# A change to a kernel

A Trainium2 kernel in Tile for eight cores. Each change is traced through the code before it is run; then its result is given, and at the end why.

## The inputs

From the reference program:

~~~python
kernel_name = 'mk_adj_preln_d1_adj_256_281715'
_drawn_inputs = setup_float32
def setup_float32(seed: int = 0):
    np.random.seed(seed)
    _w = jnp.asarray
    def _rec_inputs():
        import jax
        import jax.numpy as jnp
        _gk = jax.random.key(0)
        x = -0.0005207 + 1.001 * jax.random.normal(jax.random.fold_in(_gk, 1), (8192, 256), jnp.float32)
        _a = jax.random.bernoulli(jax.random.fold_in(_gk, 2), 0.00195312, (8192, 8192))
        _a = jnp.logical_or(_a, jnp.eye(8192, dtype=bool))
        _af = _a.astype(jnp.float32)
        adj = _af
        return x, adj
    x, adj = _rec_inputs()
    def _L0_gnn_setup():
        import jax, jax.numpy as jnp
        import numpy as np
        N = 8192
        F = 256
        NEG_INF = -9000000000000000.0
        ALPHA = 0.2
        THRESH = 1e-06
        key = jax.random.key(0)
        k1, k2, k3, k4 = jax.random.split(key, 4)
        x = jax.random.normal(k1, (N, F), jnp.float32)
        h0 = jax.random.normal(k2, (N, F), jnp.float32)
        limit = float(np.sqrt(6.0 / (2 * F + 1)) * 1.414)
        a = jax.random.uniform(k3, (2 * F, 1), jnp.float32, -limit, limit)
        temp = jnp.zeros((5,), jnp.float32)
        adj = jax.random.bernoulli(k4, 0.005, (N, N)).astype(jnp.float32)
        adj = jnp.maximum(adj, jnp.eye(N, dtype=jnp.float32))
        return {'x': x, 'h0': h0, 'a': a, 'temp': temp, 'adj': adj, 'l': 1}
    _L0_gnn_all = _L0_gnn_setup()
    _L0_gnn_in = {k: v for k, v in _L0_gnn_all.items() if k in ('h0', 'a', 'temp', )}
    del _L0_gnn_all
    return {
        "x": x,
        "adj": adj,
        "L0_gnn_h0": _L0_gnn_in["h0"],
        "L0_gnn_a": _L0_gnn_in["a"],
        "L0_gnn_temp": _L0_gnn_in["temp"],
    }
def setup_float32(seed=0):
    import zlib
    import numpy as np
    out = dict(_drawn_inputs(seed))
    spreads = {'L0_gnn_temp': (0.0, 0.8)}
    factors = {}
    for name, (base, spread) in spreads.items():
        noise = np.random.default_rng([zlib.crc32(name.encode()), seed]).standard_normal(out[name].shape)
        drawn = base * np.exp(spread * noise) if base else spread * noise
        out[name] = jnp.asarray(drawn.astype(out[name].dtype))
    for name, factor in factors.items():
        out[name] = (out[name] * factor).astype(out[name].dtype)
    return out
def setup_inputs():
    return {k: jnp.asarray(v).astype(jnp.bfloat16) for k, v in setup_float32(0).items()}
~~~

## The kernel

This version passes the check below.

~~~python
import math
import concourse.tile as tile
from concourse import bass, mybir
F32 = mybir.dt.float32
BF = mybir.dt.bfloat16
I16 = mybir.dt.int16
I32 = mybir.dt.int32
A = mybir.AluOpType
AF = mybir.ActivationFunctionType
AX = mybir.AxisListType
P = 128
F = 256
T = 8
R = 8
C = 64
HW = 258
EPS = 1e-5
THRESH = 1e-6
CLAMP = 20.0
LSC = -53.0 * math.log(2.0)
ND = 3
NSTEP = 8
def input_shard_spec():
    rows = ("core_a", "core_b", "hbm")
    return {
        "x": (rows, None),
        "adj": (rows, None),
        "L0_gnn_h0": (rows, None),
    }
def kernel(tc: tile.TileContext, ins: dict, outs: list) -> None:
    nc = tc.nc
    x, adj, h0, a_in, temp = (
        ins["x"], ins["adj"], ins["L0_gnn_h0"], ins["L0_gnn_a"], ins["L0_gnn_temp"])
    out = outs[0]
    groups = [list(range(8))]
    with tc.sbuf_pool(name="wp", bufs=1) as wp, tc.sbuf_pool(name="cp", bufs=1) as cp, \
            tc.sbuf_pool(name="hp", bufs=1) as hp:
        W = [wp.tile([P, 8, T * P], BF, name=f"W{s}") for s in range(NSTEP)]
        rbc = cp.tile([P, T * P], BF, name="rbc")
        ident = cp.tile([P, P], F32, name="ident")
        identb = cp.tile([P, P], BF, name="identb")
        onec = cp.tile([P, 1], F32, name="onec")
        onesb = cp.tile([P, 32], BF, name="onesb")
        pack = cp.tile([P, 16], BF, name="pack")
        sel = cp.tile([P, 4], F32, name="sel")
        avec = cp.tile([P, C], F32, name="avec")
        bvec = cp.tile([P, C], F32, name="bvec")
        msgf = cp.tile([P, T * HW // 2], F32, name="msgf")
        coe = cp.tile([P, 8], F32, name="coe")
        kk = cp.tile([P, 8], F32, name="kk")
        inv = cp.tile([P, T], F32, name="inv")
        rs = cp.tile([P, T], F32, name="rs")
        cst = cp.tile([P, 4], F32, name="cst")
        msg = msgf[:].bitcast(BF)
        hv = msg.rearrange("p (t d) -> p t d", d=HW)
        hallf = hp.tile([P, R, T * HW // 2], F32, name="hallf")
        hall = hallf[:].bitcast(BF)
        def hslice(c):
            return hall[:, c // T, (c % T) * HW:(c % T) * HW + 257]
        def chunk_f32(q):
            return hallf[:, 2 * q:2 * q + 2, :].rearrange("p a b -> p (a b)").rearrange("p (r f) -> p r f", r=R)
        with tc.sbuf_pool(name="natd", bufs=5) as natd, tc.sbuf_pool(name="natp", bufs=3) as natp, \
                tc.psum_pool(name="trp", bufs=3) as trp, tc.psum_pool(name="pkp", bufs=1) as pkp:
            nats = {}
            def load(t, s):
                pool = natd if t < ND else natp
                n = pool.tile([P, 1024], BF, name="nd" if t < ND else "np")
                nc.sync.dma_start(out=n[:], in_=adj[t * P:(t + 1) * P, s * 1024:(s + 1) * 1024])
                nats[t, s] = n
            def mask(t, s, eng):
                n = nats[t, s]
                if t < ND:
                    nc.vector.tensor_scalar(n[:], n[:], 0.0, 1.9921875, op0=A.is_gt, op1=A.mult)
                elif eng == "act":
                    nc.scalar.activation(n[:], n[:].bitcast(I16), AF.Sigmoid, scale=100.0, bias=cst[:, 2:3])
                else:
                    nc.vector.tensor_scalar(n[:], n[:], 0.0, None, op0=A.is_gt)
            with tc.sbuf_pool(name="s0", bufs=1) as s0:
                xs = s0.tile([P, T, F], BF, name="xs")
                xv = x.rearrange("(t p) d -> p t d", p=P)
                nc.sync.dma_start(out=xs[:, 0:4, :], in_=xv[:, 0:4, :])
                nc.scalar.dma_start(out=xs[:, 4:8, :], in_=xv[:, 4:8, :])
                abc = s0.tile([P, 2 * F], BF, name="abc")
                nc.scalar.dma_start(out=abc[:], in_=a_in.rearrange("k o -> o k").partition_broadcast(P))
                tb = s0.tile([P, 5], BF, name="tb")
                nc.scalar.dma_start(out=tb[:], in_=temp.rearrange("(o k) -> o k", o=1).partition_broadcast(P))
                for t in range(ND):
                    load(t, 0)
                for t in range(2):
                    load(t, 1)
                ones = s0.tile([P, P], F32, name="ones")
                nc.gpsimd.memset(ones[:], 1.0)
                nc.gpsimd.affine_select(out=ident[:], in_=ones[:], compare_op=A.is_equal, fill=0.0,
                                        base=0, pattern=[[-1, P]], channel_multiplier=1)
                nc.gpsimd.tensor_copy(identb[:], ident[:])
                nc.gpsimd.memset(cst[:, 0:1], LSC)
                nc.gpsimd.memset(cst[:, 1:2], EPS)
                nc.gpsimd.memset(cst[:, 2:3], -50.0)
                nc.gpsimd.memset(hv[:, :, F:F + 2], 1.0)
                nc.gpsimd.memset(onec[:], 0.5 / 32.0)
                nc.gpsimd.memset(onesb[:], 1.0)
                nc.gpsimd.memset(sel[:], 0.0)
                for g in range(ND):
                    nc.gpsimd.memset(sel[32 * g:32 * g + 32, g:g + 1], 0.5 / 32.0)
                pv = s0.tile([P, 8, 16], F32, name="pv")
                pk0 = s0.tile([P, 8, 16], F32, name="pk0")
                for k in range(8):
                    nc.gpsimd.memset(pv[:, k, :], float(2 ** k))
                nc.gpsimd.affine_select(out=pk0[:], in_=pv[:], compare_op=A.is_equal, fill=0.0,
                                        base=0, pattern=[[-16, 8], [-1, 16]], channel_multiplier=1)
                st = s0.tile([P, T, 6], F32, name="st")
                mv = s0.tile([P, T, 2], F32, name="mv")
                lv = s0.tile([P, T], F32, name="lv")
                rstd = s0.tile([P, T], F32, name="rstd")
                nb = s0.tile([P, T], F32, name="nb")
                f1 = s0.tile([P, T], F32, name="f1")
                f2own = s0.tile([P, T], F32, name="f2own")
                junk = s0.tile([P, F], F32, name="junk")
                for hf in range(2):
                    ts = slice(4 * hf, 4 * hf + 4)
                    for t in range(4 * hf, 4 * hf + 4):
                        nc.vector.bn_stats(st[:, t, :], xs[:, t, :])
                        nc.vector.bn_aggr(mv[:, t, :], st[:, t, :])
                    nc.scalar.activation(lv[:, ts], mv[:, ts, 1], AF.Ln, bias=cst[:, 1:2])
                    nc.scalar.activation(rstd[:, ts], lv[:, ts], AF.Exp, scale=-0.5)
                    nc.vector.scalar_tensor_tensor(out=nb[:, ts], in0=mv[:, ts, 0], scalar=-1.0, in1=rstd[:, ts],
                                                   op0=A.mult, op1=A.mult)
                    for t in range(4 * hf, 4 * hf + 4):
                        nc.scalar.activation(hv[:, t, 0:F], xs[:, t, :], AF.Relu, bias=nb[:, t:t + 1], scale=rstd[:, t:t + 1])
                for t in range(T):
                    nc.vector.scalar_tensor_tensor(out=junk[:], in0=hv[:, t, 0:F], scalar=1.0, in1=abc[:, F:2 * F],
                                                   op0=A.mult, op1=A.mult, accum_out=f2own[:, t:t + 1])
                f2tp = pkp.tile([P, P], F32, name="pk")
                nc.tensor.transpose(f2tp[0:8, :], f2own[:], ident[:])
                f2t = s0.tile([8, P], F32, name="f2t")
                nc.vector.tensor_copy(f2t[:], f2tp[0:8, :])
                f2all = s0.tile([C, P], F32, name="f2all")
                with tc.collective(replica_groups=groups, shared_outs=[hallf[:], f2all[:]], sems=2) as cc:
                    i1 = cc.remote_dma_broadcast_einops(f2all[:], f2t[:], remote_sem=cc.sems[1], repeat="R t p -> S (R t) p")
                    i0 = cc.remote_dma_broadcast_einops(hallf[:], msgf[:], remote_sem=cc.sems[0], repeat="R p f -> S p R f")
                    cc.wait_inc(cc.sems[1], i1, acquire=[f2all[:]])
                    cc.wait_inc(cc.sems[0], i0, acquire=[hallf[:]])
                for t in range(T):
                    nc.vector.scalar_tensor_tensor(out=junk[:], in0=hv[:, t, 0:F], scalar=1.0, in1=abc[:, 0:F],
                                                   op0=A.mult, op1=A.mult, accum_out=f1[:, t:t + 1])
                f1c = s0.tile([P, T], F32, name="f1c")
                nc.vector.tensor_scalar(f1c[:], f1[:], 0.8, CLAMP, op0=A.mult, op1=A.min)
                nc.vector.tensor_scalar(f1c[:], f1c[:], -CLAMP, None, op0=A.max)
                for hf in range(2):
                    psf = trp.tile([P, 512], F32, name="tr")
                    for t in range(4):
                        tt = hf * 4 + t
                        nc.tensor.matmul(psf[:, t * P:(t + 1) * P], lhsT=f1c[:, tt:tt + 1].to_broadcast([P, P]), rhs=ident[:],
                                         start=True, stop=True)
                    nc.scalar.activation(rbc[:, hf * 512:(hf + 1) * 512], psf[:], AF.Exp)
                e = s0.tile([P, 5], F32, name="e")
                nc.scalar.activation(e[:], tb[:], AF.Exp, scale=-1.0)
                with nc.allow_low_precision("exact powers of two"):
                    nc.vector.tensor_reduce(out=pack[:], in_=pk0[:].rearrange("p k n -> p n k"), axis=AX.X, op=A.add)
                for t in range(ND):
                    mask(t, 0, "dve")
                f2p = pkp.tile([P, P], F32, name="pk")
                nc.tensor.transpose(f2p[:, 0:C], f2all[:], ident[0:C, 0:C])
                nc.scalar.activation(avec[:], f2p[:, 0:C], AF.Exp, bias=cst[:, 0:1])
                nc.scalar.activation(bvec[:], f2p[:, 0:C], AF.Exp, bias=cst[:, 0:1], scale=0.2)
                nc.vector.tensor_scalar(e[:], e[:], 1.0, None, op0=A.add)
                nc.vector.reciprocal(coe[:, 0:5], e[:])
                om = s0.tile([P, 5], F32, name="om")
                nc.vector.tensor_scalar(om[:], coe[:, 0:5], -1.0, 1.0, op0=A.mult, op1=A.add)
                nc.vector.tensor_copy(kk[:, 0:1], om[:, 2:3])
                nc.vector.tensor_tensor(kk[:, 1:2], om[:, 1:2], coe[:, 0:1], op=A.mult)
                nc.vector.tensor_tensor(kk[:, 2:3], om[:, 1:2], om[:, 0:1], op=A.mult)
                nc.vector.tensor_scalar(kk[:, 3:4], coe[:, 3:4], -1.0, None, op0=A.mult)
            with tc.sbuf_pool(name="w2p", bufs=4) as w2p, tc.sbuf_pool(name="pkip", bufs=3) as pkip, \
                    tc.sbuf_pool(name="s1b", bufs=1) as s1b, \
                    tc.psum_pool(name="accp", bufs=3) as accp, tc.psum_pool(name="sqp", bufs=1) as sqp:
                pkis = {}
                def pack_piece(t, s):
                    if s == 0:
                        pkis[t] = pkip.tile([P, C, 16], I16, name="pki")
                    n = nats.pop((t, s))
                    pk = pkp.tile([P, P], F32, name="pk")
                    for c in range(8):
                        nc.tensor.matmul(pk[:, c * 16:(c + 1) * 16], lhsT=n[:, c * P:(c + 1) * P], rhs=pack[:],
                                         start=True, stop=True)
                    nc.scalar.copy(pkis[t][:, s * 8:(s + 1) * 8, :], pk[:].rearrange("p (c k) -> p c k", k=16))
                def square(t, s, eng):
                    w2 = w2p.tile([P, 8, P], BF, name="w2")
                    w = W[s][:, :, t * P:(t + 1) * P]
                    if eng == "act":
                        nc.scalar.activation(w2[:], w, AF.Square)
                    else:
                        nc.gpsimd.tensor_tensor(w2[:], w, w, op=A.mult)
                    return w2
                def l1(t, s, acc):
                    for c in range(8):
                        nc.tensor.matmul(acc[:, 0:257], lhsT=W[s][:, c, t * P:(t + 1) * P], rhs=hslice(s * 8 + c),
                                         start=(s == 0 and c == 0), stop=(s == NSTEP - 1 and c == 7))
                def epilogue(t, acc, ssum):
                    iv = inv[:, t:t + 1]
                    nc.vector.reciprocal(iv, acc[:, 256:257])
                    rst = rs[:, t:t + 1]
                    t1 = s1b.tile([P, 4], F32, name="t1")
                    nc.vector.tensor_tensor(t1[:, 0:1], iv, iv, op=A.mult)
                    nc.vector.tensor_tensor(rst, ssum, t1[:, 0:1], op=A.mult)
                    nc.vector.tensor_tensor(t1[:, 1:2], kk[:, 0:1], rst, op=A.subtract)
                    ft = s1b.tile([P, F], F32, name="ft")
                    nc.scalar.activation(ft[:], hv[:, t, 0:F], AF.Copy, scale=t1[:, 1:2])
                    nc.vector.scalar_tensor_tensor(out=ft[:], in0=acc[:, 0:F], scalar=iv, in1=ft[:], op0=A.mult, op1=A.add)
                    cl = s1b.tile([P, F], F32, name="cl")
                    nc.vector.tensor_scalar(cl[:], ft[:], THRESH, -THRESH, op0=A.min, op1=A.max)
                    nc.gpsimd.tensor_tensor(hv[:, t, 0:F], ft[:], cl[:], op=A.subtract)
                def sqsum(sq, rhs):
                    sqs = s1b.tile([P, 512], F32, name="sqs")
                    nc.scalar.copy(sqs[:], sq[:])
                    ssum = pkp.tile([P, P], F32, name="pk")
                    n = rhs.shape[-1]
                    for k in range(4):
                        nc.tensor.matmul(ssum[:, 0:n], lhsT=sqs[:, k * P:(k + 1) * P], rhs=rhs, start=(k == 0), stop=(k == 3))
                    return ssum
                accs = [accp.tile([P, 512], F32, name="acc") for _ in range(ND)]
                sq = sqp.tile([P, 512], F32, name="sq")
                nc.vector.memset(sq[96:128, :], 0.0)
                def sqmm1(s, w2s):
                    for j in range(2):
                        for t in range(ND):
                            nc.tensor.matmul(sq[32 * t:32 * t + 32, :], lhsT=onesb[:], rhs=w2s[t][:, 4 * j:4 * j + 4, :],
                                             start=(s == 0 and j == 0), stop=(s == NSTEP - 1 and j == 1),
                                             tile_position=(0, 32 * t))
                nextload = [(t, s) for s in range(1, NSTEP) for t in range(ND)][2:]
                prev = None
                plist = [(t, s) for t in range(ND, 6) for s in range(NSTEP)]
                for s in range(NSTEP):
                    for c in range(8):
                        cc_ = s * 8 + c
                        nc.vector.tensor_scalar(W[s][:, c, :], rbc[:], avec[:, cc_:cc_ + 1], bvec[:, cc_:cc_ + 1],
                                                op0=A.mult, op1=A.max)
                    mine = plist[3 * s:3 * s + 3]
                    for ts in mine:
                        load(*ts)
                    w2s = []
                    for t in range(ND):
                        n = nats.pop((t, s))
                        tr = trp.tile([P, 1024], BF, name="tr")
                        for c in range(8):
                            nc.tensor.transpose(tr[:, c * P:(c + 1) * P], n[:, c * P:(c + 1) * P], identb[:])
                        w = W[s][:].bitcast(I32)[:, :, t * 64:(t + 1) * 64]
                        nc.vector.tensor_tensor(w, tr[:].bitcast(I32).rearrange("p (c i) -> p c i", i=64), w, op=A.bitwise_and)
                        if s + 1 < NSTEP:
                            mask(t, s + 1, "dve") if (t, s + 1) in nats else None
                        if nextload:
                            load(*nextload.pop(0))
                    if s + 1 < NSTEP:
                        mask(2, s + 1, "dve")
                    for t in range(ND):
                        w2s.append(square(t, s, "pool" if t == 0 or (t == 1 and s % 2) else "act"))
                        if t < len(mine):
                            mask(*mine[t], "act")
                    if prev is not None:
                        for t in range(ND):
                            l1(t, s - 1, accs[t])
                        sqmm1(s - 1, prev)
                    prev = w2s
                    for ts in mine:
                        pack_piece(*ts)
                for t in range(ND):
                    l1(t, NSTEP - 1, accs[t])
                sqmm1(NSTEP - 1, prev)
                def unpack_mult(t, b):
                    mb = s1b.tile([P, 16, P], I16, name="mb")
                    for k in range(8):
                        nc.vector.tensor_scalar(mb[:, :, k * 16:(k + 1) * 16], pkis[t][:, b * 16:(b + 1) * 16, :], 1 << k, None,
                                                op0=A.bitwise_and)
                    for g in range(2):
                        w = W[2 * b + g][:, :, t * P:(t + 1) * P]
                        nc.vector.tensor_tensor(w, mb[:, g * 8:(g + 1) * 8, :], w, op=A.mult)
                plist = [(t, s) for t in range(6, T) for s in range(NSTEP)]
                first_ep = True
                for t in range(ND, T):
                    acc = accp.tile([P, 512], F32, name="acc")
                    sqt = None
                    pw = None
                    for b in range(4):
                        mine = plist[:1]
                        plist = plist[1:]
                        for ts in mine:
                            load(*ts)
                        unpack_mult(t, b)
                        w2s = [square(t, 2 * b, "act"), square(t, 2 * b + 1, "pool" if t < T - 1 else "act")]
                        for ts in mine:
                            mask(*ts, "act")
                        if first_ep:
                            first_ep = False
                            ssum = sqsum(sq, sel[:, 0:ND])
                            for tt in range(ND):
                                epilogue(tt, accs[tt], ssum[:, tt:tt + 1])
                        if b == 0:
                            sqt = sqp.tile([P, 512], F32, name="sq")
                        for s in (2 * b, 2 * b + 1):
                            l1(t, s, acc)
                        for g in range(4):
                            nc.tensor.matmul(sqt[32 * g:32 * g + 32, :], lhsT=onesb[:], rhs=w2s[g // 2][:, (g % 2) * 4:(g % 2) * 4 + 4, :],
                                             start=(b == 0), stop=(b == 3), tile_position=(0, 32 * g))
                        for ts in mine:
                            pack_piece(*ts)
                        if t == T - 1 and b == 0:
                            with tc.collective(replica_groups=groups, shared_outs=[chunk_f32(0)], sems=1) as cc:
                                i0 = cc.remote_dma_broadcast_einops(chunk_f32(0), msgf[:, 0:HW], remote_sem=cc.sems[0],
                                                                    repeat="R p f -> S p R f")
                                cc.wait_inc(cc.sems[0], i0, acquire=[chunk_f32(0)])
                    ssum = sqsum(sqt, onec[:, 0:1])
                    epilogue(t, acc, ssum[:, 0:1])
        with tc.sbuf_pool(name="s2", bufs=1) as s2, tc.sbuf_pool(name="s2b", bufs=2) as s2b, \
                tc.sbuf_pool(name="s3", bufs=2) as s3, tc.psum_pool(name="ac2", bufs=1) as ac2:
            xo = s2.tile([P, T, F], BF, name="xo")
            nc.scalar.dma_start(out=xo[:], in_=x.rearrange("(t p) d -> p t d", p=P))
            h0s = s2.tile([P, T, F], BF, name="h0s")
            nc.scalar.dma_start(out=h0s[:], in_=h0.rearrange("(t p) d -> p t d", p=P))
            rest = hallf[:, 2:8, :]
            with tc.collective(replica_groups=groups, shared_outs=[rest], sems=3) as cc:
                incs = []
                for q in range(1, 4):
                    incs.append(cc.remote_dma_broadcast_einops(chunk_f32(q), msgf[:, q * HW:(q + 1) * HW], remote_sem=cc.sems[q - 1],
                                                               repeat="R p f -> S p R f"))
                for q in range(1, 4):
                    cc.wait_inc(cc.sems[q - 1], incs[q - 1], acquire=[chunk_f32(q)])
            outown = s2.tile([P, T, F // 2], F32, name="outown")
            gg = s2.tile([P, T], F32, name="gg")
            al = s2.tile([P, T], F32, name="al")
            nc.vector.tensor_scalar(gg[:], rs[:], coe[:, 1:2], kk[:, 1:2], op0=A.mult, op1=A.add)
            nc.vector.tensor_scalar(al[:], gg[:], kk[:, 3:4], coe[:, 1:2], op0=A.mult, op1=A.add)
            nc.vector.tensor_tensor(al[:], al[:], inv[:], op=A.mult)
            be = s2.tile([P, T, F], F32, name="be")
            def feat(c):
                r, t = c // T, c % T
                q = t // 2
                v = hall[:, 2 * q:2 * q + 2, :].rearrange("p a b -> p (a b)")
                o = (r * 2 + t % 2) * HW
                return v[:, o:o + F]
            def l2(acc, t, q, first, last):
                cs = [r * T + 2 * q + j for r in range(R) for j in range(2)]
                for n, c in enumerate(cs):
                    nc.tensor.matmul(acc[:, 0:F], lhsT=W[c // 8][:, c % 8, t * P:(t + 1) * P], rhs=feat(c),
                                     start=(first and n == 0), stop=(last and n == 15))
            def fin(acc, t):
                nc.vector.scalar_tensor_tensor(out=outown[:, t, :].bitcast(BF), in0=acc[:, 0:F], scalar=al[:, t:t + 1], in1=be[:, t, :],
                                               op0=A.mult, op1=A.add)
            def prep(t):
                nc.vector.scalar_tensor_tensor(out=be[:, t, :], in0=h0s[:, t, :], scalar=kk[:, 2:3], in1=xo[:, t, :], op0=A.mult, op1=A.add)
                nc.vector.scalar_tensor_tensor(out=be[:, t, :], in0=hv[:, t, 0:F], scalar=gg[:, t:t + 1], in1=be[:, t, :], op0=A.mult, op1=A.add)
            def send(t0, n):
                ob = s3.tile([P, R, n * F // 2], F32, name="ob")
                with tc.collective(replica_groups=groups, shared_outs=[ob[:]], sems=1) as cc:
                    i0 = cc.remote_dma_broadcast_einops(ob[:], outown[:, t0:t0 + n, :].rearrange("p t d -> p (t d)"),
                                                        remote_sem=cc.sems[0], repeat="R p f -> S p R f")
                    cc.wait_inc(cc.sems[0], i0, acquire=[ob[:]])
                ov = out.rearrange("(r t p) d -> p r t d", p=P, t=T)
                for j in range(n):
                    eng = nc.sync if (t0 + j) % 2 == 0 else nc.scalar
                    eng.dma_start(out=ov[:, :, t0 + j, :], in_=ob[:, :, j * F // 2:(j + 1) * F // 2].bitcast(BF))
            for t in range(T):
                prep(t)
            acc4 = [ac2.tile([P, 512], F32, name=f"a{t}") for t in range(4)]
            for q in range(4):
                for t in range(4):
                    l2(acc4[t], t, q, q == 0, q == 3)
            for t in range(4):
                fin(acc4[t], t)
            send(0, 2)
            send(2, 2)
            for t in range(4, T):
                acc = ac2.tile([P, 512], F32, name=f"a{t}")
                for q in range(4):
                    l2(acc, t, q, q == 0, q == 3)
                fin(acc, t)
                send(t, 1)
~~~

## The check

Each version is built for the chip and then run in the instruction-level simulator with its race detector on. The run must end, and the outputs must be finite and agree with the reference within bounds. A version can fail by a data race, a semaphore race, a deadlock, NaN or inf, wrong values, a read of memory that it has not written, or a refusal by the build. The simulator fills memory that was never written with NaN and refuses most reads of bytes that still belong to an earlier tile. Tile gives a tile its slot at its first write; tiles of one tag take their slots in the order in which the code first writes them, while other ready work may be reordered; a deadlock over slots is found when the kernel is built.

## Change 1, to the kernel above

~~~diff
--- before.py
+++ after.py
@@ -33,7 +33,8 @@
         ins["x"], ins["adj"], ins["L0_gnn_h0"], ins["L0_gnn_a"], ins["L0_gnn_temp"])
     out = outs[0]
     groups = [list(range(8))]
-    with tc.sbuf_pool(name="wp", bufs=1) as wp, tc.sbuf_pool(name="cp", bufs=1) as cp, \
+    E = mybir.EngineType
+    with tc.manual_schedule(engines={E.PE, E.Activation, E.DVE}), tc.sbuf_pool(name="wp", bufs=1) as wp, tc.sbuf_pool(name="cp", bufs=1) as cp, \
             tc.sbuf_pool(name="hp", bufs=1) as hp:
         W = [wp.tile([P, 8, T * P], BF, name=f"W{s}") for s in range(NSTEP)]
         rbc = cp.tile([P, T * P], BF, name="rbc")
@@ -62,6 +63,7 @@
         with tc.sbuf_pool(name="natd", bufs=5) as natd, tc.sbuf_pool(name="natp", bufs=3) as natp, \
                 tc.psum_pool(name="trp", bufs=3) as trp, tc.psum_pool(name="pkp", bufs=1) as pkp:
             nats = {}
+            signed = set()
             def load(t, s):
                 pool = natd if t < ND else natp
                 n = pool.tile([P, 1024], BF, name="nd" if t < ND else "np")
@@ -72,7 +74,8 @@
                 if t < ND:
                     nc.vector.tensor_scalar(n[:], n[:], 0.0, 1.9921875, op0=A.is_gt, op1=A.mult)
                 elif eng == "act":
-                    nc.scalar.activation(n[:], n[:].bitcast(I16), AF.Sigmoid, scale=100.0, bias=cst[:, 2:3])
+                    nc.scalar.activation(n[:], n[:].bitcast(I16), AF.Sign, bias=cst[:, 2:3])
+                    signed.add((t, s))
                 else:
                     nc.vector.tensor_scalar(n[:], n[:], 0.0, None, op0=A.is_gt)
             with tc.sbuf_pool(name="s0", bufs=1) as s0:
@@ -95,7 +98,7 @@
                 nc.gpsimd.tensor_copy(identb[:], ident[:])
                 nc.gpsimd.memset(cst[:, 0:1], LSC)
                 nc.gpsimd.memset(cst[:, 1:2], EPS)
-                nc.gpsimd.memset(cst[:, 2:3], -50.0)
+                nc.gpsimd.memset(cst[:, 2:3], -0.5)
                 nc.gpsimd.memset(hv[:, :, F:F + 2], 1.0)
                 nc.gpsimd.memset(onec[:], 0.5 / 32.0)
                 nc.gpsimd.memset(onesb[:], 1.0)
@@ -110,26 +113,40 @@
                                         base=0, pattern=[[-16, 8], [-1, 16]], channel_multiplier=1)
                 st = s0.tile([P, T, 6], F32, name="st")
                 mv = s0.tile([P, T, 2], F32, name="mv")
-                lv = s0.tile([P, T], F32, name="lv")
                 rstd = s0.tile([P, T], F32, name="rstd")
                 nb = s0.tile([P, T], F32, name="nb")
                 f1 = s0.tile([P, T], F32, name="f1")
                 f2own = s0.tile([P, T], F32, name="f2own")
                 junk = s0.tile([P, F], F32, name="junk")
-                for hf in range(2):
+                def stats(hf):
                     ts = slice(4 * hf, 4 * hf + 4)
                     for t in range(4 * hf, 4 * hf + 4):
                         nc.vector.bn_stats(st[:, t, :], xs[:, t, :])
                         nc.vector.bn_aggr(mv[:, t, :], st[:, t, :])
-                    nc.scalar.activation(lv[:, ts], mv[:, ts, 1], AF.Ln, bias=cst[:, 1:2])
-                    nc.scalar.activation(rstd[:, ts], lv[:, ts], AF.Exp, scale=-0.5)
+                    nc.scalar.activation(rstd[:, ts], mv[:, ts, 1], AF.Sqrt, bias=cst[:, 1:2])
+                    nc.vector.reciprocal(rstd[:, ts], rstd[:, ts])
                     nc.vector.scalar_tensor_tensor(out=nb[:, ts], in0=mv[:, ts, 0], scalar=-1.0, in1=rstd[:, ts],
                                                    op0=A.mult, op1=A.mult)
-                    for t in range(4 * hf, 4 * hf + 4):
-                        nc.scalar.activation(hv[:, t, 0:F], xs[:, t, :], AF.Relu, bias=nb[:, t:t + 1], scale=rstd[:, t:t + 1])
-                for t in range(T):
-                    nc.vector.scalar_tensor_tensor(out=junk[:], in0=hv[:, t, 0:F], scalar=1.0, in1=abc[:, F:2 * F],
-                                                   op0=A.mult, op1=A.mult, accum_out=f2own[:, t:t + 1])
+                def act_h(t):
+                    nc.scalar.activation(hv[:, t, 0:F], xs[:, t, :], AF.Relu, bias=nb[:, t:t + 1], scale=rstd[:, t:t + 1])
+                def dve_h(t):
+                    nc.vector.tensor_scalar(hv[:, t, 0:F], xs[:, t, :], rstd[:, t:t + 1], nb[:, t:t + 1], op0=A.mult, op1=A.add)
+                    nc.vector.tensor_scalar(hv[:, t, 0:F], hv[:, t, 0:F], 0.0, None, op0=A.max)
+                def dot(t, dst, o):
+                    nc.vector.scalar_tensor_tensor(out=junk[:], in0=hv[:, t, 0:F], scalar=1.0, in1=abc[:, o:o + F],
+                                                   op0=A.mult, op1=A.mult, accum_out=dst[:, t:t + 1])
+                stats(0)
+                for t in range(4):
+                    act_h(t)
+                stats(1)
+                for t in (4, 5):
+                    act_h(t)
+                for t in range(3):
+                    dot(t, f2own, F)
+                for t in (6, 7):
+                    dve_h(t)
+                for t in (3, 6, 7, 4, 5):
+                    dot(t, f2own, F)
                 f2tp = pkp.tile([P, P], F32, name="pk")
                 nc.tensor.transpose(f2tp[0:8, :], f2own[:], ident[:])
                 f2t = s0.tile([8, P], F32, name="f2t")
@@ -141,8 +158,7 @@
                     cc.wait_inc(cc.sems[1], i1, acquire=[f2all[:]])
                     cc.wait_inc(cc.sems[0], i0, acquire=[hallf[:]])
                 for t in range(T):
-                    nc.vector.scalar_tensor_tensor(out=junk[:], in0=hv[:, t, 0:F], scalar=1.0, in1=abc[:, 0:F],
-                                                   op0=A.mult, op1=A.mult, accum_out=f1[:, t:t + 1])
+                    dot(t, f1, 0)
                 f1c = s0.tile([P, T], F32, name="f1c")
                 nc.vector.tensor_scalar(f1c[:], f1[:], 0.8, CLAMP, op0=A.mult, op1=A.min)
                 nc.vector.tensor_scalar(f1c[:], f1c[:], -CLAMP, None, op0=A.max)
@@ -183,7 +199,12 @@
                     for c in range(8):
                         nc.tensor.matmul(pk[:, c * 16:(c + 1) * 16], lhsT=n[:, c * P:(c + 1) * P], rhs=pack[:],
                                          start=True, stop=True)
-                    nc.scalar.copy(pkis[t][:, s * 8:(s + 1) * 8, :], pk[:].rearrange("p (c k) -> p c k", k=16))
+                    dst = pkis[t][:, s * 8:(s + 1) * 8, :]
+                    src = pk[:].rearrange("p (c k) -> p c k", k=16)
+                    if (t, s) in signed:
+                        nc.scalar.activation(dst, src, AF.Copy, scale=0.5, bias=127.5)
+                    else:
+                        nc.scalar.copy(dst, src)
                 def square(t, s, eng):
                     w2 = w2p.tile([P, 8, P], BF, name="w2")
                     w = W[s][:, :, t * P:(t + 1) * P]
@@ -210,9 +231,11 @@
                     cl = s1b.tile([P, F], F32, name="cl")
                     nc.vector.tensor_scalar(cl[:], ft[:], THRESH, -THRESH, op0=A.min, op1=A.max)
                     nc.gpsimd.tensor_tensor(hv[:, t, 0:F], ft[:], cl[:], op=A.subtract)
-                def sqsum(sq, rhs):
+                def sqevac(sq):
                     sqs = s1b.tile([P, 512], F32, name="sqs")
                     nc.scalar.copy(sqs[:], sq[:])
+                    return sqs
+                def sqsum(sqs, rhs):
                     ssum = pkp.tile([P, P], F32, name="pk")
                     n = rhs.shape[-1]
                     for k in range(4):
@@ -274,26 +297,30 @@
                     for g in range(2):
                         w = W[2 * b + g][:, :, t * P:(t + 1) * P]
                         nc.vector.tensor_tensor(w, mb[:, g * 8:(g + 1) * 8, :], w, op=A.mult)
-                plist = [(t, s) for t in range(6, T) for s in range(NSTEP)]
-                first_ep = True
+                todo = []
+                def finish_tile():
+                    for fn in todo:
+                        fn()
+                    todo.clear()
+                sqs0 = sqevac(sq)
+                def first_epilogues():
+                    ssum = sqsum(sqs0, sel[:, 0:ND])
+                    for tt in range(ND):
+                        epilogue(tt, accs[tt], ssum[:, tt:tt + 1])
+                todo.append(first_epilogues)
                 for t in range(ND, T):
-                    acc = accp.tile([P, 512], F32, name="acc")
-                    sqt = None
-                    pw = None
+                    acc = trp.tile([P, 512], F32, name="tr")
+                    plist = [(t + 2, s) for s in range(NSTEP)] if 6 <= t + 2 < T else []
                     for b in range(4):
-                        mine = plist[:1]
-                        plist = plist[1:]
+                        mine = plist[2 * b:2 * b + 2]
                         for ts in mine:
                             load(*ts)
                         unpack_mult(t, b)
+                        if b == 2:
+                            finish_tile()
                         w2s = [square(t, 2 * b, "act"), square(t, 2 * b + 1, "pool" if t < T - 1 else "act")]
-                        for ts in mine:
-                            mask(*ts, "act")
-                        if first_ep:
-                            first_ep = False
-                            ssum = sqsum(sq, sel[:, 0:ND])
-                            for tt in range(ND):
-                                epilogue(tt, accs[tt], ssum[:, tt:tt + 1])
+                        for k, ts in enumerate(mine):
+                            mask(*ts, "act" if k == 0 else "dve")
                         if b == 0:
                             sqt = sqp.tile([P, 512], F32, name="sq")
                         for s in (2 * b, 2 * b + 1):
@@ -308,8 +335,12 @@
                                 i0 = cc.remote_dma_broadcast_einops(chunk_f32(0), msgf[:, 0:HW], remote_sem=cc.sems[0],
                                                                     repeat="R p f -> S p R f")
                                 cc.wait_inc(cc.sems[0], i0, acquire=[chunk_f32(0)])
-                    ssum = sqsum(sqt, onec[:, 0:1])
-                    epilogue(t, acc, ssum[:, 0:1])
+                    sqs = sqevac(sqt)
+                    def last(t=t, acc=acc, sqs=sqs):
+                        ssum = sqsum(sqs, onec[:, 0:1])
+                        epilogue(t, acc, ssum[:, 0:1])
+                    todo.append(last)
+                finish_tile()
         with tc.sbuf_pool(name="s2", bufs=1) as s2, tc.sbuf_pool(name="s2b", bufs=2) as s2b, \
                 tc.sbuf_pool(name="s3", bufs=2) as s3, tc.psum_pool(name="ac2", bufs=1) as ac2:
             xo = s2.tile([P, T, F], BF, name="xo")
~~~

### Trace

1. Hunks in order.
 - (a) `tc.manual_schedule(engines={E.PE, E.Activation, E.DVE})` wraps everything.
 - (b) A `signed` set is added.
 - (c) `mask` on ACT uses `AF.Sign`, and `cst[:, 2:3]` becomes -0.5.
 - (d) `lv` goes, `rstd` comes from Sqrt and `reciprocal`, and tiles 6 and 7 of `hv` are made on DVE.
 - (e) The `dot` order changes.
 - (f) `pack_piece` rescales signed pieces.
 - (g) `sqsum` is split into `sqevac` and `sqsum`.
 - (h) Second phase: `acc` moves to tag "tr" of `trp`, epilogues are deferred through `todo`, and tiles 6 and 7 load two pieces per `b`.

2. Hunk (c): is Sign plus rescale the same mask? Read as I16, a bf16 0 is 0 and 1.0 is 0x3F80 = 16256. With bias -0.5 the arguments are -0.5 and 16255.5, so `n` becomes -1 or +1, both exact in bf16. `pack` holds 2^k at row 16k+n, so a packed column sums eight signed powers: S lies in -255..255 and is odd. `scale=0.5, bias=127.5` gives (S+255)/2, an integer in 0..255. For all -1 it is 0; for bit 0 alone S = -253 and the result is 1. This equals the 0/1 packing, and storing it as I16 loses nothing.

3. Can a piece be rescaled under the wrong form? `signed.add((t, s))` runs in `mask` while the code is traced, and `pack_piece(*ts)` comes after `mask` in both phases. In the second phase `"act" if k == 0 else "dve"` adds only the first of each pair; the other is 0/1 and takes `nc.scalar.copy`. First-phase tiles 0..2 never reach `pack_piece`. The forms match.

4. Hunk (d). `rstd = 1/sqrt(var + eps)` replaces exp(-0.5 ln(var + eps)). The Trainium skill's ScalarE page advises Sqrt and VectorE's reciprocal over Rsqrt, and measures Sqrt at most 58 ULP off in [1,2), far below bf16 spacing. The bias `cst[:, 1:2]` is written on Pool and is a tracked tile. `dve_h` passes two [P,1] scalars, both F32, so they share a dtype. It rounds to bf16 before the max; Relu rounds after it. Rounding keeps sign, so the values agree.

5. Are all `f2own` columns written? Dots cover 0,1,2 and then 3,6,7,4,5: eight columns. `act_h` covers 0..5 and `dve_h` 6,7. Columns F:F+2 still come from Pool's memset. `lv` has no remaining reader.

6. PSUM in (h). Banks: `trp` 3, `pkp` 1, `accp` 3, `sqp` 1, total 8, unchanged. `acc` is [P,512] F32, 2 KiB, the same as [P,1024] BF. Lifetime: acc(3) is first written by `l1` at t=3, b=0 and last read in `last` at t=4, b=2. acc(4) is written from t=4, b=0, so two are live. acc(5) starts at t=5, b=0, after acc(3) is done. Three slots suffice. `accs` stay in `accp` until t=3, b=2, and nothing else now asks for that tag.

7. `sqs` has one slot. `sqs0` is read at t=3, b=2; the next `sqevac(sqt)` is after b=3. sqs(3) is read at t=4, b=2 and sqs(4) written after t=4's b=3. The final `finish_tile()` sits outside the `t` loop and drains t=7. The closure binds `t=t, acc=acc, sqs=sqs`, so no late binding occurs. `sqp`: `sq` is evacuated before `sqt` first writes; each `sqt` is evacuated before the next b=0.

8. Does fixed order on three engines close a cycle through `w2p` (4 slots)? Step s=0 holds three. In step 1, t=0 (Pool) takes the fourth; t=1 (Pool) and t=2 (ACT) need slots freed by `sqmm1(0, prev)`, printed later. PE's path there is step-1 transposes, `l1` for s=0, `sqmm1(0)`. The transposes need DVE masks and DVE reads of `tr`; `sqmm1(0)` needs step-0 squares. None needs an ACT instruction behind the blocked square: step 0's copies out of `pk` precede it on ACT. In step 2, t=1 and t=2 are on ACT and wait for `sqmm1(1)`, which needs step-1 squares, already earlier on ACT or Pool. Step 7 repeats this, and the tail `sqmm1(7)` frees the rest. No cycle.

9. `natp` has 3 slots. At t=4, b=0 pieces (6,0),(6,1) take two. At b=1, (6,2) takes the third and (6,3) waits for `pack_piece(6,0)` on PE at b=0. That needs ACT's mask at b=0 and `pk`, all earlier on their engines. DVE's mask at b=1 waits on that load, and PE's b=0 work needs only DVE's b=0 unpack and masks. At b=2 `sqsum` takes the one `pk` slot after (6,2),(6,3) are copied by ACT; the epilogue reads it on DVE before (6,4) asks. This closes.

10. Epilogue order: `ft` and `cl` have one slot. For tt=1 ACT's `ft` write waits for Pool's subtract of tt=0. Pool's next square, (3,5), follows in `w2` order after ACT's (3,4), which is behind the epilogues, so Pool is not made to wait on it first. Open again at t=7, where all squares are on ACT: still no dependence backwards.

11. `pkis` has 3 slots: tile 6 first writes at t=4, b=0, after `unpack_mult(3, 3)` was the last read of tile 3. Tile 7 at t=5 takes tile 4's. The plists give 8 pieces each for t=4 and t=5, and none for t=3, 6, 7. Every piece of 6 is packed before t=6 unpacks.

12. The chunk-0 collective at t=7, b=0 sends `msgf[:, 0:HW]`, tiles 0 and 1, finished at t=3, b=2. It overwrites `hallf[:, 0:2]`, chunks 0..15, whose last readers are `l1` of s=0,1 printed just above. Deferred epilogue 6 (t=7, b=2) and 7 (after the loop) touch `hv` tiles in chunk 3, sent later under `rest`. They do not read `hall`.

13. Third phase under fixed ACT order: ACT carries only DMA issues there, `xo` and `h0s` first and then output halves waiting on `ob`. No ACT compute is needed by PE or DVE behind them. `ob` has two slots, each freed by its own output DMAs. How `manual_schedule` places semaphores is not printed; the language gives that task to Tile.

14. Weighing: values match by arithmetic, every slot rotates with a release already reachable, and reads follow writes. The riskiest change is the fixed order against `w2p`'s four slots; `sqmm1(s - 1, prev)` depending only on step s-1 squares closes it. A residual doubt is builder handling of `manual_schedule` and a slot cycle, so a deadlock would be the likeliest failure. The forecast is a pass.

Verdict before the run: it passes the check (chance of passing: 83 in 100).

### Result

The version passed the check.

## Why change 1 passed

A near version deadlocked:

~~~text
concourse.bass_interp.DeadlockException: Deadlock detected!
Tile np_1526 (needed by I-1527, InstDMACopy from kernel.py::70) is waiting for a slot of tag 'np' (without tag= or offset=, a tile's tag is its name) of pool 'natp' (bufs=3); all of that tag's slots are held by np_1461, np_1463, np_1524.
Tile sq_1482 (needed by I-1499, InstMatmult from kernel.py::325) is waiting for a slot of tag 'sq' (without tag= or offset=, a tile's tag is its name) of pool 'sqp' (bufs=1); all of that tag's slots are held by sq_1294.
If the tiles on a line above must be live at the same time, raise bufs= for their tag or give some of them another tag.
[cut]
~~~

From that version to this one:

~~~diff
--- before.py
+++ after.py
@@ -124,5 +124,6 @@
                         nc.vector.bn_stats(st[:, t, :], xs[:, t, :])
                         nc.vector.bn_aggr(mv[:, t, :], st[:, t, :])
-                    nc.vector.tensor_scalar(rstd[:, ts], mv[:, ts, 1], EPS, -0.5, op0=A.add, op1=A.pow)
+                    nc.scalar.activation(rstd[:, ts], mv[:, ts, 1], AF.Sqrt, bias=cst[:, 1:2])
+                    nc.vector.reciprocal(rstd[:, ts], rstd[:, ts])
                     nc.vector.scalar_tensor_tensor(out=nb[:, ts], in0=mv[:, ts, 0], scalar=-1.0, in1=rstd[:, ts],
                                                    op0=A.mult, op1=A.mult)
@@ -231,7 +232,9 @@
                     nc.vector.tensor_scalar(cl[:], ft[:], THRESH, -THRESH, op0=A.min, op1=A.max)
                     nc.gpsimd.tensor_tensor(hv[:, t, 0:F], ft[:], cl[:], op=A.subtract)
-                def sqsum(sq, rhs):
+                def sqevac(sq):
                     sqs = s1b.tile([P, 512], F32, name="sqs")
                     nc.scalar.copy(sqs[:], sq[:])
+                    return sqs
+                def sqsum(sqs, rhs):
                     ssum = pkp.tile([P, P], F32, name="pk")
                     n = rhs.shape[-1]
@@ -300,6 +303,7 @@
                         fn()
                     todo.clear()
+                sqs0 = sqevac(sq)
                 def first_epilogues():
-                    ssum = sqsum(sq, sel[:, 0:ND])
+                    ssum = sqsum(sqs0, sel[:, 0:ND])
                     for tt in range(ND):
                         epilogue(tt, accs[tt], ssum[:, tt:tt + 1])
@@ -332,6 +336,7 @@
                                                                     repeat="R p f -> S p R f")
                                 cc.wait_inc(cc.sems[0], i0, acquire=[chunk_f32(0)])
-                    def last(t=t, acc=acc, sqt=sqt):
-                        ssum = sqsum(sqt, onec[:, 0:1])
+                    sqs = sqevac(sqt)
+                    def last(t=t, acc=acc, sqs=sqs):
+                        ssum = sqsum(sqs, onec[:, 0:1])
                         epilogue(t, acc, ssum[:, 0:1])
                     todo.append(last)
~~~

The place where it could most easily have broken is `sq`, the only slot of `sqp` (bufs=1), with ACT, PE and DVE kept in written order. In the near version the copy `nc.scalar.copy(sqs[:], sq[:])` sat inside the deferred `sqsum`, so tile t's `sqt` was read only at b == 2 of tile t+1.

The message names the waiter: `sq_1482`, needed by a matmul, with the slot held by `sq_1294`. These are the `sqt` of t=4 and of t=3. The numbers from `sq_1482` to `np_1524` fit sixteen `l1` matmuls, four `sqt` matmuls and two packed pieces, so `np_1461` and `np_1463` are the two pieces of a b=0. The 188 numbers from `sq_1294` to `sq_1482` are too few for a tile that packs eight pieces, so the earlier tile is t=3 and the pieces are (6,0) and (6,1). PE at t=4, b=0 then stops at the `sqt` matmul. Behind it stands `pack_piece(6, 0)`. ACT's copy out of that `pk` precedes the b == 2 copy that would free `sq_1294`, so the cycle closes. The `np_1526` wait is its consequence: the held pieces are packed by PE behind the stop. At t=3 no pieces are loaded, so the same deferral closes no cycle there.

Now `sqs = sqevac(sqt)` stands right after tile t's b loop, and `sqs0 = sqevac(sq)` before the t loop. On ACT each copy precedes the next tile's squares and needs only PE work already issued; only the sums and epilogues stay deferred. The diff's other change, `rstd` by Sqrt and `reciprocal` in place of `A.pow`, stands before the first collective and touches no slot of `sqp` or `natp`. The slot rule is Tile's, as the message states it; the orders come from the code.

On a chip. No chip run of this version is shown, and a pass in the simulator leaves that open.

The trace in hindsight. The decisive line is in step 7: "each `sqt` is evacuated before the next b=0". Step 14 ranks another place riskiest, `w2p`'s four slots, so the tightest slot got one sentence without the ACT copy out of `pk` that would close a cycle.

Step 9 is false in "PE's b=0 work needs only DVE's b=0 unpack and masks". The `sqt` matmuls also need the squares from ACT and Pool, and their slot needs ACT's `sqevac` of the previous tile; that last need is the link the near version broke.

The result settles step 14's doubt about `manual_schedule` and a slot cycle for this build. Step 13 leaves semaphore placement to unprinted code.

To carry over. When a manual schedule fixes engine order and an epilogue is deferred into the next tile, check for each bufs=1 PSUM tag that the copy freeing the slot stands, on its engine, before any instruction that needs work queued behind the next tile's first write of that tag.
